# A change to a kernel

A Trainium2 kernel in raw Bass. Each change is traced through the code before it is run; then its result is given, and at the end why.

## The inputs

From the reference program:

~~~python
kernel_name = 'mk_decoder_preln_d2_seqx_r4_22b0cf'
~~~

The reference program's inputs, by name, type and shape:

~~~text
x: float32 [4, 1024, 256]
ctx_1024: float32 [4, 154, 256]
L0_attn_qkv_w: float32 [256, 768]
L0_attn_qkv_b: float32 [768]
L0_attn_w1_write: float32 [256, 64]
L0_attn_w2_write: float32 [256, 64]
L0_attn_w1_read: float32 [256, 64]
L0_attn_w2_read: float32 [256, 64]
L0_attn_kv_geo_w: float32 [256, 512]
L0_attn_out_w: float32 [256, 256]
L0_attn_out_b: float32 [256]
L0_attn_kv_gate: float32 []
L0_attn_mem_scale: float32 [16]
L0_attn_decay_logits: float32 [16]
L0_xattn_Wq: float32 [256, 256]
L0_xattn_bq: float32 [256]
L0_xattn_Wk: float32 [256, 256]
L0_xattn_bk: float32 [256]
L0_xattn_Wv: float32 [256, 256]
L0_xattn_bv: float32 [256]
L0_xattn_Wo: float32 [256, 256]
L0_xattn_bo: float32 [256]
L0_ffn_w1: float32 [1024, 256]
L0_ffn_conv_w: float32 [1024, 1, 3]
L0_ffn_conv_b: float32 [1024]
L0_ffn_w2: float32 [256, 1024]
L1_attn_w_in: float32 [768, 256]
L1_attn_b_in: float32 [768]
L1_attn_w_out: float32 [256, 256]
L1_attn_b_out: float32 [256]
L1_xattn_Wq: float32 [256, 256]
L1_xattn_bq: float32 [256]
L1_xattn_Wk: float32 [256, 256]
L1_xattn_bk: float32 [256]
L1_xattn_Wv: float32 [256, 256]
L1_xattn_bv: float32 [256]
L1_ffn_router_w: float32 [16, 256]
L1_ffn_router_bias: float32 [16]
L1_ffn_up_proj: float32 [16, 256, 128]
L1_ffn_gate_proj: float32 [16, 256, 128]
L1_ffn_down_proj: float32 [16, 128, 256]
L1_ffn_sh_gate: float32 [256, 256]
L1_ffn_sh_up: float32 [256, 256]
L1_ffn_sh_down: float32 [256, 256]
~~~

## The kernel

This version passes the check below. Parts that the changes do not touch are left out, as marked.

~~~python
import math
from contextlib import ExitStack
import numpy as np
import concourse.bass as bass
import concourse.mybir as mybir
F32 = mybir.dt.float32
BF16 = mybir.dt.bfloat16
U32 = mybir.dt.uint32
F32R = mybir.dt.float32r
ALU = mybir.AluOpType
ACT = mybir.ActivationFunctionType
AX = mybir.AxisListType
P = 128
B, T, D, S = 4, 1024, 256, 154
NT = T // P
KD = D // P
H, DH = 16, 16
# ... lines 18 to 21 left out
HALF = 512
# ... lines 23 to 29 left out
HID = 1024
NH = HID // P
# ... lines 32 to 36 left out
ROUND = 12582912.0
# ... lines 38 to 48 left out
    def up(self, name, *key, by=1):
        self.count[name] = self.count.get(name, 0) + by
        self.values[(name, *key)] = self.count[name]
        return self.sem(name), by
    def at(self, name, *key):
        return self.sem(name), self.values.get((name, *key), 1)
class Queue:
    def __init__(self, engine):
        self.engine, self.met = engine, {}
    def wait_ge(self, sem, value):
        if self.met.get(sem.name, 0) < value:
            self.met[sem.name] = value
            self.engine.wait_ge(sem, value)
class Area:
    def __init__(self, whole, words):
        self.whole, self.words, self.at = whole, words, 0
    def take(self, *shape, dtype=F32):
        n = math.prod(shape)
        words = n if dtype in (F32, F32R) else n // 2
        assert self.at + words <= self.words, (self.at + words, self.words)
        v = self.whole[:, self.at:self.at + words]
        self.at += words
        if dtype == BF16:
            v = v.bitcast(dtype)
        if len(shape) == 1:
            return v
        names = "abcde"[:len(shape)]
        sizes = dict(zip(names[1:], shape[1:]))
        return v.rearrange(f"p ({' '.join(names)}) -> p {' '.join(names)}", **sizes)
# ... lines 78 to 82 left out
def widen(ap, n):
    shape = list(ap.shape)
    shape[-1] = n
    return ap.broadcast_to(shape)
# ... lines 87 to 114 left out
def attention_plan(keys, causal, lead, extra):
# ... lines 116 to 131 left out
    def add(*pieces):
# ... lines 133 to 171 left out
def build_program(nc, io, known):
    ctx = ExitStack()
    with ctx:
        m = Marks(nc, ctx, known)
        up, at = m.up, m.at
        sb = lambda name, *shape, dtype=F32: ctx.enter_context(nc.sbuf_tensor(name, [P, *shape], dtype))
        queues = pe, act, dve, pool, sp = [Queue(e) for e in (nc.tensor, nc.scalar, nc.vector, nc.gpsimd, nc.sync)]
        psum = ctx.enter_context(nc.psum_tensor("psum", [P, 8, HALF], F32))
        bank = lambda k: psum[:, k, :]
        banks = lambda k, n: psum[:, k:k + n, :]
        flat_banks = lambda k, n: banks(k, n).rearrange("p a b -> p (a b)")
        resident = {}
# ... lines 184 to 186 left out
        ident = resident["ident"]
        ident_bf = sb("ident_bf", P, dtype=BF16)
        tri_bf = sb("tri_bf", 2 * P, dtype=BF16)
        ones = sb("ones", P)
        w1q = sb("w1q", KD, HID, dtype=BF16)
        w2q = sb("w2q", NH, D, dtype=BF16)
        wscale = sb("wscale", 8)
# ... lines 194 to 197 left out
        xn = sb("xn", NT, D)
# ... lines 199 to 201 left out
        small = sb("small", 488)
# ... lines 203 to 215 left out
        def own(ins, *event):
            name, *key = event or ("dve_step",)
            ins.then_inc(*up(name, *key))
            dve.wait_ge(m.sem(name), m.count[name])
# ... lines 220 to 223 left out
        PADDED = NH * (T + 2)
        setup = Area(work, words)
        w1f, w2f, tri = setup.take(KD, HID), setup.take(NH, D), setup.take(2 * P)
        both = ((w1f, w1q), (w2f, w2q))
        def setup_sync():
# ... lines 229 to 231 left out
            for name, t in resident.items():
                nc.sync.dma_start(t[tuple(slice(None) for _ in t.shape)], io["r_" + name]).then_inc(*up("constants_loaded", by=16))
# ... lines 234 to 267 left out
        def setup_scalar():
# ... lines 269 to 271 left out
            nc.scalar.activation(small[:, 16:32], resident["logits"][:, :], ACT.Sigmoid).then_inc(*up("decays"))
# ... lines 273 to 278 left out
        def norm_vector(tag, i):
            dve.wait_ge(m.sem("dve_step"), m.count.get("dve_step", 0))
# ... lines 281 to 284 left out
            dve.wait_ge(m.sem("dve_step"), m.count["dve_step"])
# ... lines 286 to 289 left out
            nc.vector.tensor_scalar(s2, variance_of(i0), LN_EPS, None, ALU.add).then_inc(*up("variance", tag, i0))
# ... lines 291 to 293 left out
            own(nc.vector.tensor_tensor(s1, s1, s2, ALU.mult))
            own(nc.vector.tensor_tensor(s0, s0, s1, ALU.add))
            own(nc.vector.tensor_scalar(s0, s0, 0.5, None, ALU.mult))
            own(nc.vector.reciprocal(rstd[:, i0:i0 + HT], s0))
            for j in range(i0, i0 + HT):
                nc.vector.tensor_scalar(xn[:, j, :], x[:, j, :], mv[:, 2 * j:2 * j + 1], rstd[:, j:j + 1],
                                        ALU.subtract, ALU.mult).then_inc(*up("normed", tag, j))
        def root_scalar(tag, half):
            s0, s1, s2 = root_parts(half * HT)
            act.wait_ge(*at("variance", tag, half * HT))
            nc.scalar.activation(s0, s2, ACT.Sqrt).then_inc(*up("root", tag, half * HT))
        def turn_tensor(tag, j):
            pe.wait_ge(*at("normed", tag, 2 * j + 1))
            for a in range(2):
                for k in range(KD):
                    ins = nc.tensor.transpose(bank(j)[:, (2 * a + k) * P:(2 * a + k + 1) * P],
                                              xn[:, 2 * j + a, k * P:(k + 1) * P], ident[:, :])
            ins.then_inc(*up("rows_turned", tag, j))
        def turn_scalar(tag, j):
            act.wait_ge(*at("rows_turned", tag, j))
            dst = xT[:, :, 1 + 2 * P * j:1 + 2 * P * (j + 1)].rearrange("p k (a c) -> p a k c", a=2)
            nc.scalar.copy(dst, bank(j).rearrange("p (a k c) -> p a k c", a=2, k=KD)).then_inc(*up("turned", tag, j))
# ... lines 316 to 324 left out
        area = Area(work, words)
        q_cut, k_cut = (area.take(STACK, KD, T, dtype=BF16) for _ in range(2))
        q_words, k_words = (work[:, n * STACK * KD * HALF:(n + 1) * STACK * KD * HALF].rearrange("p (j k t) -> p j k t", j=STACK, k=KD) for n in range(2))
        q_raw, k_raw, k_geo = q_words[:, 4:6], k_words[:, 1:3], k_words[:, 4:6]
        PAIRS_AT = area.at
        k_pair, q_pair = (area.take(SLOTS, 2, T, dtype=BF16) for _ in range(2))
        probs = area.take(4, 2, HALF)
        kept = area.take(HALF)
        top_rows = area.take(2, P, dtype=BF16)
        area.at = words - (NT + 2) * VW
        V_both = area.take(NT + 2, VW)
        V, V_ctx = V_both[:, 0:NT], V_both[:, NT:]
        heads_of = lambda v: v[:, :, 0:H * VP].rearrange("p i (h c) -> p i h c", c=VP)[:, :, :, 0:DH]
        V_heads, V_ctx_heads = heads_of(V), heads_of(V_ctx)
        o_rows, oT = xn[:, :, :], xT[:, :, 1:1 + T]
        area.at = STACK * KD * HALF
        ctx_cut = area.take(STACK, KD, S, dtype=BF16)
# ... lines 342 to 347 stand in the diff
        turned_write = area.take(3, T)
        prods = area.take(2 * NT, PAIRS, H)
        turned_read = area.take(3, T)
        lines_area = Area(work, words)
        lines_area.at = PAIRS_AT
        L, N = (lines_area.take(2 * NT, 6, H) for _ in range(2))
        lines_area.at = PAIRS_AT + 3 * T + 2 * NT * PAIRS * H
        LN = lines_area.take(2 * NT, 6, H)
# ... lines 356 to 371 stand in the diff
        E = area.take(2, S)
        ET = area.take(2, 2, P)
        TH = 2 * NT
        tops = small[:, 0:6 * TH].rearrange("p (two n) -> p two n", two=2)
        top_both = small[:, 328:328 + 2 * TH].rearrange("p (two n) -> p two n", two=2)
        inverse = small[:, 96:96 + TH]
        top_columns = small[:, 424:424 + PARTS * TH].bitcast(BF16).rearrange("p (two n) -> p two n", two=2)
        top_rest = small[:, 424 + PARTS * TH:424 + (PARTS + 1) * TH]
        LOADED = tuple(f"head_loaded_{j}" for j in range(2 * CROSS_SLOTS))
        ROWS_LANDED = tuple(f"top_rows_landed_{j}" for j in range(CROSS_SLOTS))
# ... lines 382 to 406 left out
        def heads_tensor(A, entered):
            a, ring = A.tag, A.ring()
            entered(pe)
            def take(*piece):
                place, freed = ring[piece]
                if freed:
                    pe.wait_ge(*at(*freed))
                return bank(place)
            for kind, *key in A.plan:
                if kind == "first":
# ... lines 417 to 423 left out
                    diagonal = A.causal and n == P and all(s0 == P * i for i, _, s0 in pieces)
                    for c, (i, part, s0) in enumerate(pieces):
                        masked = A.causal and s0 <= P * i < s0 + n and not diagonal
                        ins = nc.tensor.matmul(dst[:, c * n:(c + 1) * n], A.q_pair[0:ROWS, slot, h, P * i:P * (i + 1)], A.k_of(pair, h)[0:ROWS, s0:s0 + n],
                                               start=True, stop=not masked, skip_group_check=True)
                        if masked:
                            ins = nc.tensor.matmul(dst[:, c * n + P * i - s0:(c + 1) * n], ident_bf[:, :], tri_bf[:, 0:s0 + n - P * i],
                                                   start=False, stop=True, skip_group_check=True)
# ... lines 432 to 454 left out
                elif kind == "value":
# ... lines 456 to 461 left out
                    for par in range(2):
                        for h in range(2):
                            V_head = A.V[0:size, s, VP * (2 * pair + h):VP * (2 * pair + h) + HP]
                            rows = slice(HP * (2 * par + h), HP * (2 * par + h + 1))
                            if len(A.steps[s]) == 2:
                                part = [p for _, p, _ in A.steps[s]].index(par)
                                i0, _, many = A.steps[s][part]
                                moving = probs[0:size, A.number[(pair, s, part)] % 4, h, 0:P * many]
                                dst = bank(7)[rows, P * (i0 // 2):P * (i0 // 2 + many)]
                            else:
                                i0, _, tiles = A.steps[s][0]
# ... lines 473 to 488 left out
                elif kind == "top":
# ... lines 490 to 492 left out
                    nc.tensor.transpose(dst.bitcast(BF16)[0:PARTS * TH, 0:P], top_columns[:, pair % 2, :], ident_bf[:, :]).then_inc(*up("top_spun", a, pair))
# ... lines 494 to 502 left out
        def heads_scalar(A):
            a, ring = A.tag, A.ring()
            nc.scalar.activation(small[:, 420:421], ident[:, 0:1], ACT.Exp)
            for kind, *key in A.plan:
                if kind == "score":
# ... lines 508 to 512 left out
                    nc.scalar.activation(probs[0:size, n % 4, :, 0:P * many], banks(2 * (n % 2), 2)[0:size, :, 0:P * many],
                                         ACT.Exp, scale=DH ** -0.5).then_inc(*up("prob", a, n))
                elif kind == "gather":
# ... lines 516 to 519 left out
                    nc.scalar.copy(kept, bank(7)).then_inc(*up("gathered", a, pair))
                elif kind == "top":
# ... lines 522 to 525 left out
                    nc.scalar.copy(top_rows[0:PARTS * TH, pair % 2, :], bank(ring[(kind, *key)][0]).bitcast(BF16)[0:PARTS * TH, 0:P]).then_inc(*up("top_turned", a, pair))
                elif kind == "turn":
                    k, half = key
                    act.wait_ge(*at("out_spun", a, *key))
                    nc.scalar.copy(oT[:, k, HALF * half:HALF * (half + 1)], bank(ring[(kind, *key)][0])).then_inc(*up("out_turned", a, *key))
                elif kind == "context":
                    context_scalar(*key, bank(ring[(kind, *key)][0]))
        def heads_vector(A):
            a, ring = A.tag, A.ring()
            own(nc.vector.memset(tops, -3e38))
            for kind, *key in A.plan:
# ... lines 537 to 554 left out
                elif kind == "norm":
# ... lines 556 to 563 left out
                    nc.vector.tensor_tensor(out, src[:, :, :, 0:DH], spread(over, 3, DH), ALU.mult).then_inc(*up("normalised", a, pair))
        def heads_gpsimd(A):
            a = A.tag
            for kind, *key in A.plan:
                if kind == "top":
# ... lines 569 to 577 left out
                    nc.gpsimd.tensor_tensor(column(2), top_rest, column(1), ALU.subtract).then_inc(*up("top_cut", a, pair))
# ... lines 579 to 626 left out
        def out_vector(A, tag):
            dve.wait_ge(*at("filled", A.tag))
            for i in range(NT):
                dve.wait_ge(*at("out_projected", tag, i))
                nc.vector.tensor_tensor(x[:, i, :], x[:, i, :], bank(4 + i % 4)[:, 0:D], ALU.add).then_inc(*up("added", tag, i))
                dve.wait_ge(*at("added", tag, i))
                norm_vector(tag, i)
        def out_gpsimd(A, bias):
            nc.gpsimd.tensor_tensor(x[:, :, :], x[:, :, :], spread(bias, 1, NT), ALU.add).then_inc(*up("filled", A.tag))
# ... lines 636 to 651 left out
        def project_turned(out, w, k, tag, half):
            for a in range(KD):
                for j in (2 * half, 2 * half + 1):
                    pe.wait_ge(*at("turned", tag, j))
                ins = nc.tensor.matmul(out, w[:, a, P * k:P * (k + 1)], xT[:, a, 1 + HALF * half:1 + HALF * (half + 1)],
                                       start=(a == 0), stop=(a == KD - 1))
            return ins
        def gated_tensor():
# ... lines 660 to 670 left out
            for n, (name, k, half) in enumerate(in_units):
# ... lines 672 to 674 left out
                project_turned(bank(n % 4), w, k, "in", half).then_inc(*up("unit_projected_in", n))
# ... lines 676 to 704 left out
        def gated_scalar():
            for j in range(NT // 2):
                act.wait_ge(*at("points", j))
                nc.scalar.copy(lines[:, 2 * j:2 * j + 2, :].rearrange("p a c -> p (a c)"), bank(4 + j)).then_inc(*up("points_copied", j))
            for n, (name, k, half) in enumerate(in_units):
                if n == 4:
                    act.wait_ge(*at("norms_squared"))
                    nc.scalar.activation(s0, n2, ACT.Sqrt).then_inc(*up("norms"))
# ... lines 713 to 715 left out
                else:
                    dst, bias = {"q": (q_raw, "in_qb"), "k": (k_raw, "in_kb")}[name]
# ... lines 718 to 720 left out
            for i in range(NT):
                act.wait_ge(*at("values_projected", i))
                nc.scalar.copy(V_heads[:, i], bank(i % 4)[:, 0:D].rearrange("p (h d) -> p h d", d=DH))
                nc.scalar.copy(v_geo[:, i, :], bank(i % 4)[:, D:2 * D]).then_inc(*up("values_copied", i))
            for n in range(6):
                w, q = divmod(n, 3)
                act.wait_ge(*at("products_turned", n))
                nc.scalar.copy((turned_write, turned_read)[w][0:CR, q, :], flat_banks(4 + 2 * (n % 2), 2)[0:CR, :]).then_inc(*up("products_copied", n))
# ... lines 729 to 742 left out
        def keys_high(n):
            k, half = divmod(n, 2)
            act.wait_ge(*at("keys_full", n))
            nc.scalar.copy(half_of(k_cut[:, 0], k, half), raw_half(k_raw, k, half)).then_inc(*up("keys_high", n))
        def keys_middle(n):
            k, half = divmod(n, 2)
            act.wait_ge(*at("keys_rest", n))
            nc.scalar.copy(half_of(k_cut[:, 3], k, half), raw_half(k_raw, k, half)).then_inc(*up("keys_middle", n))
# ... lines 751 to 755 left out
        def double_queries(k, *event):
            nc.vector.tensor_copy(q_cut[:, 3:5, k], q_cut[:, 0:2, k])
            nc.vector.tensor_copy(q_cut[:, 5, k], q_cut[:, 0, k]).then_inc(*up(*event))
        def double_keys(cut, k, *event):
            nc.vector.tensor_copy(cut[:, 1:3, k], spread(cut[:, 0, k], 1, 2))
            nc.vector.tensor_copy(cut[:, 4, k], cut[:, 3, k]).then_inc(*up(*event))
        def gated_gpsimd():
# ... lines 763 to 774 left out
            nc.gpsimd.tensor_tensor(V_heads, V_heads, by_head(v_geo), ALU.add).then_inc(*up("values_ready_own"))
            pool.wait_ge(*at("values_ready_own"))
        def gated_vector():
# ... lines 778 to 820 left out
            nc.vector.tensor_tensor(read[:, :, 1:T], read[:, :, 1:T], turned_write[0:CR, :, 0:T - 1], ALU.mult).then_inc(*up("read_lines"))
            for n in range(4):
# ... lines 823 to 827 left out
                nc.vector.tensor_tensor(raw, raw, part, ALU.add).then_inc(*up("keys_full", n))
# ... lines 829 to 836 left out
            nc.vector.tensor_tensor(gate[:, :, :], bank(4)[:, 0:H * NT].rearrange("p (i h) -> p i h", h=H),
                                    spread(mem_decay[:, :], 1, NT), ALU.mult).then_inc(*up("gate_logits"))
            dve.wait_ge(*at("gate_sigmoid"))
            nc.vector.tensor_scalar(gate[:, :, :], gate[:, :, :], resident["kv_gate"][:, 0:1], None, ALU.mult).then_inc(*up("gate_ready"))
        def keys_rest(n):
# ... lines 842 to 844 left out
            nc.vector.tensor_tensor(raw, raw, half_of(k_cut[:, 0], k, half), ALU.subtract).then_inc(*up("keys_rest", n))
# ... lines 846 to 880 left out
        def context_gpsimd(n):
            pool.wait_ge(*at("context_copied", "own", n))
            if n == KD:
                bias = resident["cross_vb"][:, :].rearrange("p (h d) -> p h d", d=DH)
                nc.gpsimd.tensor_tensor(V_ctx_heads[:, 0], V_ctx_heads[:, 0], bias, ALU.add)
                size = CTX[1]
                nc.gpsimd.tensor_tensor(V_ctx_heads[0:size, 1], V_ctx_heads[0:size, 1], bias[0:size], ALU.add).then_inc(*up("values_ready_cross"))
            else:
                if n == 0:
                    pool_own(nc.gpsimd.memset(ctx_stacks[ROWS:MORE_ROWS], -1.0))
                nc.gpsimd.tensor_tensor(k_turn[:, n, 0], k_turn[:, n, 0], resident["cos"][:, 0:S], ALU.mult)
                pool_own(nc.gpsimd.tensor_tensor(k_turn[:, n, 1], k_turn[:, n, 1], resident["sin"][:, 0:S], ALU.mult))
                pool_own(nc.gpsimd.tensor_tensor(k_turn[:, n, 0], k_turn[:, n, 0], k_turn[:, n, 1], ALU.add))
# ... lines 894 to 903 left out
        def cross_tensor(half):
            for n in (2 * half, 2 * half + 1):
# ... lines 906 to 908 left out
                for j, w in enumerate(("cross_q", "cross_q_swapped")):
                    ins = project_turned(bank(cross_banks[n] + j), resident[w], k, "own", half)
                ins.then_inc(*up("cross_projected", n))
        def cross_scalar():
            for n, (k, half) in enumerate(cross_units):
                act.wait_ge(*at("cross_rotated", n))
                nc.scalar.copy(half_of(q_cut[:, 0], k, half), raw_half(q_raw, k, half)).then_inc(*up("cross_high", n))
# ... lines 916 to 918 left out
        def cross_middle(n):
            k, half = cross_units[n]
            act.wait_ge(*at("cross_rest", n))
            nc.scalar.copy(half_of(q_cut[:, 1], k, half), raw_half(q_raw, k, half)).then_inc(*up("cross_middle", n))
        def cross_vector():
            for n, (k, half) in enumerate(cross_units):
                dve.wait_ge(*at("cross_projected", n))
                for j, (bias, wave) in enumerate((("cross_qb", "cos"), ("cross_qb_swapped", "sin"))):
                    ins = nc.vector.scalar_tensor_tensor(out=rot[:, j, :], in0=bank(cross_banks[n] + j), scalar=resident[bias][:, k:k + 1],
                                                         in1=resident[wave][:, HALF * half:HALF * (half + 1)], op0=ALU.add, op1=ALU.mult)
                own(ins)
                own(nc.vector.tensor_tensor(raw_half(q_raw, k, half), rot[:, 0, :], rot[:, 1, :], ALU.add), "cross_rotated", n)
# ... lines 931 to 936 left out
        def cross_rest(n):
            k, half = cross_units[n]
            raw = raw_half(q_raw, k, half)
            dve.wait_ge(*at("cross_high", n))
            nc.vector.tensor_tensor(raw, raw, half_of(q_cut[:, 0], k, half), ALU.subtract).then_inc(*up("cross_rest", n))
        def cross_gpsimd():
            for n, (k, half) in enumerate(cross_units):
                pool.wait_ge(*at("cross_middle", n))
                nc.gpsimd.tensor_tensor(half_of(q_cut[:, 2], k, half), raw_half(q_raw, k, half), half_of(q_cut[:, 1], k, half), ALU.subtract) \
                    .then_inc(*up("cross_cut", n))
        def cross_queries(k):
# ... lines 948 to 1022 stand in the diff
                turn_scalar("feed", j)
# ... lines 1024 to 1075 stand in the diff
            for n, (name, k, half) in enumerate(second_units):
                if n < 4:
                    pe.wait_ge(*at("turned", "feed", 3))
                project_turned(bank(n), resident["qkv1"][:, :, second_parts[name][0]], k, "feed", half).then_inc(*up("second_projected", n))
            for i in range(NT):
                pe.wait_ge(*at("second_rest", i))
                project(bank(i)[:, 0:D], lambda k: x_tile("feed", i, k), resident["qkv1"][:, :, 2 * D:3 * D]).then_inc(*up("second_values", i))
        def second_scalar():
            for n, (name, k, half) in enumerate(second_units):
                _, bias, cut, _, parts = second_parts[name]
                act.wait_ge(*at("second_projected", n))
                nc.scalar.activation(half_of(cut[:, parts[0]], k, half), bank(n), ACT.Identity, bias=resident[bias][:, k:k + 1]).then_inc(*up("second_high", n))
# ... lines 1088 to 1090 left out
        def second_middle(n):
            name, k, half = second_units[n]
            _, _, cut, rest, parts = second_parts[name]
            act.wait_ge(*at("second_rest", n))
            nc.scalar.copy(half_of(cut[:, parts[1]], k, half), raw_half(rest, k, half)).then_inc(*up("second_middle", n))
        def second_vector():
            for n, (name, k, half) in enumerate(second_units):
                _, bias, cut, rest, parts = second_parts[name]
                dve.wait_ge(*at("second_high", n))
                nc.vector.scalar_tensor_tensor(out=raw_half(rest, k, half), in0=bank(n), scalar=resident[bias][:, k:k + 1],
                                               in1=half_of(cut[:, parts[0]], k, half), op0=ALU.add, op1=ALU.subtract).then_inc(*up("second_rest", n))
# ... lines 1102 to 1104 left out
            for i in range(NT):
                dve.wait_ge(*at("second_values", i))
                ins = nc.vector.tensor_tensor(V_heads[:, i], bank(i)[:, 0:D].rearrange("p (h d) -> p h d", d=DH),
                                              resident["second_vb"][:, :].rearrange("p (h d) -> p h d", d=DH), ALU.add)
                if i == 3:
                    second_doubles(3)
            ins.then_inc(*up("values_ready_second"))
        def second_doubles(group):
            name, k, _ = second_units[2 * group]
            dve.wait_ge(*at("second_cut", 2 * group + 1))
            if name == "q":
                double_queries(k, "second_queries", k)
            else:
                double_keys(k_cut, k, "second_keys", k)
        def second_gpsimd():
            pool.wait_ge(*at("fed", NT - 1))
            pool_own(nc.gpsimd.memset(k_pair[ROWS:MORE_ROWS], -1.0))
            pool.wait_ge(*at("normed", "feed", NT - 1))
            for n, (name, k, half) in enumerate(second_units):
                _, _, cut, rest, parts = second_parts[name]
                pool.wait_ge(*at("second_middle", n))
                nc.gpsimd.tensor_tensor(half_of(cut[:, parts[2]], k, half), raw_half(rest, k, half), half_of(cut[:, parts[1]], k, half), ALU.subtract) \
                    .then_inc(*up("second_cut", n))
        def second_queries(k):
            sp.wait_ge(*at("second_queries", k))
        def second_keys(k):
            sp.wait_ge(*at("second_keys", k))
        def second_banks_free(queue):
            queue.wait_ge(*at("values_ready_second"))
        wide_top, wide_sum = small[:, 400:408], small[:, 408:416]
        WSCALE = D ** -0.5
        def wide_tensor():
# ... lines 1137 to 1139 left out
            for mm in range(KD):
                for half in range(2):
                    for k in range(KD):
                        ins = nc.tensor.matmul(bank(n), resident["wide_q"][:, k, P * mm:P * (mm + 1)],
                                               xT[:, k, 1 + HALF * half:1 + HALF * (half + 1)], start=(k == 0), stop=(k == KD - 1))
# ... lines 1145 to 1155 left out
            for i in range(NT + 2):
# ... lines 1157 to 1163 left out
                if 0 <= i - 1 < NT:
# ... lines 1165 to 1169 left out
                    nc.tensor.transpose(t_bank[:, 0:P], E[:, j % 2, 0:P], ident[:, :])
                    nc.tensor.transpose(t_bank[0:CTX[1], P:2 * P], E[:, j % 2, P:S], ident[:, :]).then_inc(*up("wide_probs", j))
# ... lines 1172 to 1179 left out
            for j in range(NT // 2):
                turn_tensor("wide", j)
        def wide_scalar():
            n = 0
            for mm in range(KD):
                for half in range(2):
                    act.wait_ge(*at("wide_projected", n))
                    nc.scalar.activation(wide_qT[:, mm, HALF * half:HALF * (half + 1)], bank(n), ACT.Identity,
                                         bias=resident["wide_qb"][:, mm:mm + 1]).then_inc(*up("wide_copied", n))
# ... lines 1189 to 1193 left out
            for i in range(NT + 1):
# ... lines 1195 to 1200 left out
                if i:
# ... lines 1202 to 1206 left out
                    nc.scalar.copy(ET[0:CTX[1], j % 2, 1, :], bank(2 + j % 2)[0:CTX[1], P:2 * P]).then_inc(*up("wide_turned", j))
# ... lines 1208 to 1212 left out
        def wide_vector():
# ... lines 1214 to 1217 left out
            for i in range(NT + 2):
                if i < NT:
                    dve.wait_ge(*at("wide_scored", i))
                    own(nc.vector.tensor_reduce(wide_top[:, i:i + 1], bank(i % 2)[:, 0:S], AX.X, ALU.max))
                    nc.vector.tensor_scalar(wide_top[:, i:i + 1], wide_top[:, i:i + 1], -WSCALE, None, ALU.mult).then_inc(*up("wide_top", i))
                if i >= 2:
# ... lines 1224 to 1227 left out
                    nc.vector.scalar_tensor_tensor(out=x[:, j, :], in0=bank(4 + j % 2)[:, 0:D], scalar=wide_sum[:, j:j + 1], in1=x[:, j, :],
                                                   op0=ALU.mult, op1=ALU.add).then_inc(*up("wide_added", j))
# ... lines 1230 to 1232 left out
        rounded.at = PADDED
# ... lines 1234 to 1254 left out
        def expert_sync(b):
# ... lines 1256 to 1275 left out
            for half in range(2):
                i0, i1 = NT // 2 * half, NT // 2 * (half + 1)
                sp.wait_ge(*at("out_ready", i1 - 1))
                nc.sync.dma_start(io["out"][bass.ds(b, 1), P * i0:P * i1, :].rearrange("b (i p) d -> p (b i) d", p=P),
                                  xn[:, i0:i1, :]).then_inc(*up("out_stored", half, by=16))
# ... lines 1281 to 1358 left out
        def expert_scalar():
            act.wait_ge(*at("turned", "wide", 3))
            for half in range(2):
                cols = slice(HALF * half, HALF * (half + 1))
                nc.scalar.copy(x_high[:, :, cols], xT[:, :, 1 + cols.start:1 + cols.stop]).then_inc(*up("x_rounded", half))
            act.wait_ge(*at("best_gap"))
            nc.scalar.activation(pr[:, 1, :], pr[:, 0, :], ACT.Exp).then_inc(*up("best_exp"))
            for u in range(2 * LAST + 2):
                if u == 2:
                    act.wait_ge(*at("weights_turned"))
                    nc.scalar.copy(combT[0:NE, :], flat_banks(0, 2)[0:NE, :]).then_inc(*up("combine_turned"))
# ... lines 1370 to 1372 left out
                nc.scalar.activation(silu[:, u % 2, :], bank(2 * (u % 2)), ACT.Silu).then_inc(*up("unit_silu", u))
# ... lines 1374 to 1376 left out
                nc.scalar.copy(hid_high[:, u % 4, :], full[:, u % 2, :]).then_inc(*up("unit_rounded", u))
        def expert_vector():
# ... lines 1379 to 1389 left out
            nc.vector.tensor_tensor(pr[:, 0, :], best[:, :, 1], best[:, :, 0], ALU.subtract).then_inc(*up("best_gap"))
# ... lines 1391 to 1393 left out
            def unit(u):
# ... lines 1395 to 1403 left out
                if 1 <= e <= NE:
                    dve.wait_ge(*at(ROW_LOADED[e % 2], e))
                    nc.vector.tensor_tensor(value, value, row[e % 2][:, HALF * half:HALF * (half + 1)], ALU.mult).then_inc(*up("unit_full", u))
# ... lines 1407 to 1410 left out
                nc.vector.tensor_tensor(hid_low[:, u % 4, :], value, hid_high[:, u % 4, :].bitcast(F32), ALU.subtract).then_inc(*up("unit_ready", u))
# ... lines 1412 to 1423 left out
            nc.vector.tensor_tensor(comb, comb, onehot, ALU.add).then_inc(*up("combined"))
            for u in range(2, 2 * LAST + 2):
                unit(u)
            for i in range(NT):
                dve.wait_ge(*at("unit_down", 2 * LAST + i // 4))
                nc.vector.tensor_tensor(xn[:, i, :], x[:, i, :], expert_out[:, i, :], ALU.add).then_inc(*up("out_ready", i))
        own_heads, cross_heads, second_heads = (heads[tag] for tag in ("own", "cross", "second"))
        def tensor_program():
            for k in range(KD):
                for i, n in enumerate(CTX):
                    ins = nc.tensor.transpose(bank(7)[:, k * 256 + P * i:k * 256 + P * i + n], ctx_rows[0:n, i, P * k:P * (k + 1)], ident[0:n, 0:n])
            ins.then_inc(*up("context_turned"))
            for j in range(NT // 2):
                turn_tensor("in", j)
            gated_tensor()
            heads_tensor(own_heads, gated_banks_free)
            out_tensor(own_heads, "own", resident["out0"])
            turn_tensor("own", 0)
            turn_tensor("own", 1)
            cross_tensor(0)
            turn_tensor("own", 2)
            turn_tensor("own", 3)
# ... lines 1446 to 1452 left out
            for j in range(NT // 2):
                turn_tensor("second", j)
            wide_tensor()
            expert_tensor()
        def scalar_program():
            act.wait_ge(*at("context_turned"))
            nc.scalar.copy(ctxT[:, :, :], bank(7).rearrange("p (k s) -> p k s", k=KD)[:, :, 0:S]).then_inc(*up("context_columns"))
            root_scalar("in", 0)
            root_scalar("in", 1)
            for j in range(NT // 2):
                turn_scalar("in", j)
# ... lines 1464 to 1484 left out
            feed_vector()
            second_vector()
            heads_vector(second_heads)
            out_vector(second_heads, "second")
            wide_vector()
            expert_vector()
        def gpsimd_program():
            gated_gpsimd()
            out_gpsimd(own_heads, resident["out0_b"][:, :])
            heads_gpsimd(own_heads)
# ... lines 1495 to 1500 stand in the diff
            expert_gpsimd()
        def sync_program(b):
            heads_sync(own_heads, gated_queries, gated_keys)
            context_sync()
            heads_sync(cross_heads, cross_queries, None)
            heads_sync(second_heads, second_queries, second_keys)
            expert_sync(b)
        setup_sync()
        setup_tensor()
# ... lines 1510 to 1532 left out
def constants():
    f = 1.0 / 10000.0 ** (np.arange(0, DH, 2, dtype=np.float32) / DH)
    angle = np.outer(np.arange(T, dtype=np.float32), f)
# ... lines 1536 to 1546 left out
    return {"ident": np.eye(P, dtype=np.float32), "tri": tri, "iota": rows(np.arange(NE, dtype=np.float32)),
            "pair_spread": np.ascontiguousarray(np.repeat(pair_sum, DH, 2)), "cos": turned(cos), "sin": turned(sin)}
def kernel(**i):
# ... lines 1550 to 1555 left out
    columns = lambda v: np.ascontiguousarray(v.reshape(-1, P).T)
    swapped = lambda w: w.reshape(*w.shape[:-1], -1, 2)[..., ::-1].reshape(w.shape)
    logit = i[L0 + "decay_logits"]
    resident = {
        **constants(),
        "geo": tiles(np.concatenate([points(i[L0 + n]) for n in ("w1_write", "w2_write", "w1_read", "w2_read")], 1)),
        "qkv": tiles(i[L0 + "qkv_w"]), "in_qb": columns(i[L0 + "qkv_b"][0:D]), "in_kb": columns(i[L0 + "qkv_b"][D:2 * D]),
        "in_vb": rows(i[L0 + "qkv_b"][2 * D:]), "kv_geo": tiles(i[L0 + "kv_geo_w"]),
        "out0": tiles(i[L0 + "out_w"]), "out0_b": rows(i[L0 + "out_b"]),
# ... lines 1565 to 1573 left out
        "conv_w": tiles(i[F0 + "conv_w"].reshape(HID, 3)), "conv_b": tiles(i[F0 + "conv_b"].reshape(HID, 1)).reshape(P, NH),
# ... lines 1575 to 1601 left out
~~~

## The check

Each version is built for the chip and then run in the instruction-level simulator with its race detector on. The run must end, and the outputs must be finite and agree with the reference within bounds. A version can fail by a data race, a semaphore race, a deadlock, NaN or inf, wrong values, a read of memory that it has not written, or a refusal by the build. The simulator fills memory that was never written with NaN and refuses most reads of bytes that still belong to an earlier tile.

## Change 1, to the kernel above

~~~diff
--- before.py
+++ after.py
@@ -342,6 +342,7 @@
         ctx_stacks = area.take(H, S, dtype=BF16)
         k_turn = area.take(KD, 2, S)
         rot = area.take(2, HALF)
+        W1_AT = area.at
         area.at = PAIRS_AT
         q_more_pairs = area.take(CROSS_SLOTS, 2, T, dtype=BF16)
         area.at = PAIRS_AT
@@ -356,16 +357,13 @@
         n2, s0, s1, rn = (lines_area.take(2 * NT * H) for _ in range(4))
         area.at = PAIRS_AT + 2 * SLOTS * T
         key_gate = area.take(KD, T)
+        area.at = W1_AT
+        w1_wide = area.take(KD, HID)
         area.at = 0
-        hid_flat = area.take(NH * (T + 2))
-        hid = hid_flat.rearrange("p (m t) -> p m t", m=NH)
-        area.at = PADDED
+        hq = area.take(NH, T, dtype=BF16)
+        absolute, hi = area.take(2, T), area.take(T)
+        area.at = PAIRS_AT
         conv = area.take(NH, T)
-        whole = area.take(T)
-        xqT = area.take(KD, T, dtype=BF16)
-        diag = [area.take(NT, P) for _ in range(2)]
-        xqb = hid_flat[:, 0:NT * D // 2].bitcast(BF16).rearrange("p (i d) -> p i d", i=NT)
-        hq = hid_flat[:, 2 * (T + 2):2 * (T + 2) + NH * T // 2].bitcast(BF16).rearrange("p (m t) -> p m t", m=NH)
         area.at = 0
         wide_qT, wide_kT = area.take(KD, T), area.take(KD, S)
         wide_v = area.take(2, D)
@@ -948,75 +946,64 @@
             sp.wait_ge(*at("cross_doubled", k))
         def cross_banks_free(queue):
             queue.wait_ge(*at("cross_rotated", 3))
-        q_top, q_inv, q_scale = (small[:, 400 + NT * j:400 + NT * (j + 1)] for j in range(3))
-        hi = hid[:, 0, 0:T]
-        def rows_vector(columns, tag):
-            for i in range(NT):
-                ins = nc.vector.tensor_scalar(diag[tag][:, i, :], ident[:, :], columns[:, i:i + 1], None, ALU.mult)
-            ins.then_inc(*up("diagonals", tag))
-        def rows_tensor(tag):
-            pe.wait_ge(*at("diagonals", tag))
-            for i in range(NT):
-                ins = nc.tensor.matmul(flat_banks(6, 2)[:, P * i:P * (i + 1)], ones[:, :], diag[tag][:, i, :], start=True, stop=True)
-            ins.then_inc(*up("rows_spread", tag))
-        def rows_scalar(tag):
-            act.wait_ge(*at("rows_spread", tag))
-            nc.scalar.copy(whole, flat_banks(6, 2)).then_inc(*up("rows_ready", tag))
-        def quantiser(w_inverse):
-            own(nc.vector.tensor_scalar(q_top, q_top, 1e-5, None, ALU.max))
+        q_top, q_inv, q_scale, q_last = (small[:, 400 + NT * j:400 + NT * (j + 1)] for j in range(4))
+        hidden_banks = lambda mm: flat_banks(2 * (mm % 3), 2)
+        fed = lambda i: bank(2 + i // 2)[:, D * (i % 2):D * (i % 2 + 1)]
+        def quantiser(w_inverse, *event):
             own(nc.vector.reciprocal(q_scale, q_top))
-            own(nc.vector.tensor_scalar(q_scale, q_scale, 127.0, None, ALU.mult))
+            own(nc.vector.tensor_scalar(q_scale, q_scale, 127.0, None, ALU.mult), *event)
             own(nc.vector.tensor_scalar(q_inv, q_top, 1.0 / 127.0, w_inverse, ALU.mult, ALU.mult))
         def feed_tensor():
-            pe.wait_ge(*at("quantised"))
-            for k in range(KD):
+            for j in range(NT // 2):
+                turn_tensor("quantised", j)
+            pe.wait_ge(*at("weights_wide"))
+            for mm in range(NH):
+                if mm >= 3:
+                    pe.wait_ge(*at("convolved", mm - 3))
+                for half in range(2):
+                    ins = project_turned(bank(2 * (mm % 3) + half), w1_wide, mm, "quantised", half)
+                ins.then_inc(*up("hidden_projected", mm))
+            pe.wait_ge(*at("raised", NH - 2))
+            for i in range(NT):
+                ins = nc.tensor.transpose(flat_banks(0, 2)[:, P * i:P * (i + 1)], hi[:, P * i:P * (i + 1)], ident[:, :])
+            ins.then_inc(*up("tops_turned", 0))
+            pe.wait_ge(*at("activated", NH - 1))
+            for i in range(NT):
+                ins = nc.tensor.transpose(flat_banks(4, 2)[:, P * i:P * (i + 1)], conv[:, NH - 1, P * i:P * (i + 1)], ident[:, :])
+            ins.then_inc(*up("tops_turned", 1))
+            pe.wait_ge(*at("hidden_scale"))
+            for i in range(NT):
+                ins = nc.tensor.matmul(flat_banks(6, 2)[:, P * i:P * (i + 1)], widen(q_scale[:, i:i + 1], P), ident[:, :], start=True, stop=True)
+                if i % 4 == 3:
+                    ins.then_inc(*up("rows_spread", i // 4))
+            for mm in range(NH):
+                pe.wait_ge(*at(QUANTISED[mm % 2], mm))
                 for i in range(NT):
-                    ins = nc.tensor.transpose(bank(k).bitcast(BF16)[:, P * i:P * (i + 1)], xqb[:, i, P * k:P * (k + 1)], ident_bf[:, :])
-                ins.then_inc(*up("quantised_turned", k))
-            rows_tensor(0)
-            pe.wait_ge(*at("quantised_copied", KD - 1))
-            pe.wait_ge(*at("rows_ready", 0))
-            for n in range(2 * NH):
-                mm, half = divmod(n, 2)
-                if n >= 6:
-                    pe.wait_ge(*at("hidden", n - 6))
-                for k in range(KD):
-                    ins = nc.tensor.matmul(bank(n % 6), w1q[:, k, P * mm:P * (mm + 1)], xqT[:, k, HALF * half:HALF * (half + 1)],
-                                           start=(k == 0), stop=(k == KD - 1))
-                ins.then_inc(*up("hidden_projected", n))
-            pe.wait_ge(*at("raised", NH - 1))
-            for i in range(NT):
-                ins = nc.tensor.transpose(flat_banks(0, 2)[:, P * i:P * (i + 1)], hi[:, P * i:P * (i + 1)], ident[:, :])
-            ins.then_inc(*up("tops_turned"))
-            rows_tensor(1)
-            for mm in range(NH):
-                pe.wait_ge(*at("hidden_quantised", mm))
-                if mm == 0:
-                    pe.wait_ge(*at("rows_ready", 1))
-                for i in range(NT):
-                    ins = nc.tensor.matmul(bank(i)[:, 0:D], hq[:, mm, P * i:P * (i + 1)], w2q[:, mm, :],
-                                           start=(mm == 0), stop=(mm == NH - 1), skip_group_check=True)
+                    ins = nc.tensor.matmul(fed(i), hq[:, mm, P * i:P * (i + 1)], w2q[:, mm, :],
+                                           start=(mm == 0 and i % 2 == 0), stop=(mm == NH - 1), skip_group_check=True)
                     if mm == NH - 1:
                         ins.then_inc(*up("fed", i))
             for j in range(NT // 2):
                 turn_tensor("feed", j)
+        QUANTISED = ("even_quantised", "odd_quantised")
         def feed_scalar():
-            for k in range(KD):
-                act.wait_ge(*at("quantised_turned", k))
-                nc.scalar.copy(xqT[:, k, :], bank(k).bitcast(BF16)).then_inc(*up("quantised_copied", k))
-            rows_scalar(0)
-            w = resident["conv_w"]
+            nc.scalar.activation(small[:, 432:433], ident[:, 0:1], ACT.Silu)
+            for j in range(NT // 2):
+                turn_scalar("quantised", j)
             for mm in range(NH + 1):
                 if mm < NH:
-                    act.wait_ge(*at("hidden", 2 * mm + 1))
-                    nc.scalar.activation(conv[:, mm, :], hid[:, mm, 1:1 + T], ACT.Identity,
-                                         bias=resident["conv_b"][:, mm:mm + 1], scale=w[:, mm, 1:2]).then_inc(*up("middle", mm))
+                    act.wait_ge(*at("hidden_projected", mm))
+                    nc.scalar.activation(conv[:, mm, :], hidden_banks(mm), ACT.Identity, bias=resident["conv_b"][:, mm:mm + 1],
+                                         scale=resident["conv_w"][:, mm, 1:2]).then_inc(*up("middle", mm))
                 if mm:
                     act.wait_ge(*at("convolved", mm - 1))
                     nc.scalar.activation(conv[:, mm - 1, :], conv[:, mm - 1, :], ACT.Silu).then_inc(*up("activated", mm - 1))
+                if 0 < mm < NH:
                     act.wait_ge(*at("activated", mm - 1))
-                    nc.scalar.activation(hid[:, mm - 1, 0:T], conv[:, mm - 1, :], ACT.Abs).then_inc(*up("absolute", mm - 1))
-            rows_scalar(1)
+                    if mm >= 4:
+                        act.wait_ge(*at("raised", mm - 3))
+                    nc.scalar.activation(absolute[:, (mm - 1) % 2] if mm > 1 else hi, conv[:, mm - 1, :], ACT.Abs).then_inc(*up("absolute", mm - 1))
+            nc.scalar.activation(small[:, 432:433], ident[:, 0:1], ACT.Sqrt)
             root_scalar("feed", 0)
             root_scalar("feed", 1)
             for j in range(NT // 2):
@@ -1024,52 +1011,50 @@
         def feed_vector():
             dve.wait_ge(*at("normed", "cross", NT - 1))
             own(nc.vector.tensor_reduce(q_top, xn[:, :, :], AX.X, ALU.max, apply_absolute_value=True))
+            own(nc.vector.tensor_scalar(q_top, q_top, 1e-5, None, ALU.max))
             quantiser(wscale[:, 0:1])
             for i in range(NT):
                 ins = nc.vector.tensor_scalar(xn[:, i, :], xn[:, i, :], q_scale[:, i:i + 1], ROUND, ALU.mult, ALU.add)
             own(ins)
-            nc.vector.tensor_scalar(xqb, xn[:, :, :], ROUND, None, ALU.subtract).then_inc(*up("quantised"))
-            rows_vector(q_inv, 0)
-            dve.wait_ge(*at("quantised_copied", KD - 1))
-            dve.wait_ge(*at("rows_ready", 0))
-            for col in (0, T + 1):
-                nc.vector.memset(hid[:, :, col:col + 1], 0.0)
+            for i in range(NT):
+                nc.vector.tensor_scalar(xn[:, i, :], xn[:, i, :], ROUND, q_inv[:, i:i + 1], ALU.subtract, ALU.mult).then_inc(*up("normed", "quantised", i))
             w = resident["conv_w"]
-            for mm in range(NH + 2):
+            for mm in range(NH + 1):
                 if mm < NH:
-                    for half in range(2):
-                        n = 2 * mm + half
-                        dve.wait_ge(*at("hidden_projected", n))
-                        nc.vector.tensor_tensor(hid[:, mm, 1 + HALF * half:1 + HALF * (half + 1)], bank(n % 6),
-                                                whole[:, HALF * half:HALF * (half + 1)], ALU.mult).then_inc(*up("hidden", n))
-                if 1 <= mm <= NH:
-                    c = conv[:, mm - 1, :]
-                    dve.wait_ge(*at("middle", mm - 1))
-                    own(nc.vector.scalar_tensor_tensor(out=c, in0=hid[:, mm - 1, 0:T], scalar=w[:, mm - 1, 0:1], in1=c,
+                    c, h = conv[:, mm, :], hidden_banks(mm)
+                    dve.wait_ge(*at("middle", mm))
+                    own(nc.vector.scalar_tensor_tensor(out=c[:, 1:T], in0=h[:, 0:T - 1], scalar=w[:, mm, 0:1], in1=c[:, 1:T],
                                                        op0=ALU.mult, op1=ALU.add))
-                    nc.vector.scalar_tensor_tensor(out=c, in0=hid[:, mm - 1, 2:2 + T], scalar=w[:, mm - 1, 2:3], in1=c,
-                                                   op0=ALU.mult, op1=ALU.add).then_inc(*up("convolved", mm - 1))
-                if mm == 2:
-                    dve.wait_ge(*at("absolute", 0))
-                if mm > 2:
+                    nc.vector.scalar_tensor_tensor(out=c[:, 0:T - 1], in0=h[:, 1:T], scalar=w[:, mm, 2:3], in1=c[:, 0:T - 1],
+                                                   op0=ALU.mult, op1=ALU.add).then_inc(*up("convolved", mm))
+                if mm >= 3:
                     dve.wait_ge(*at("absolute", mm - 2))
                     if mm > 3:
                         dve.wait_ge(*at("raised", mm - 3))
-                    nc.vector.tensor_tensor(hi, hi, hid[:, mm - 2, 0:T], ALU.max).then_inc(*up("raised", mm - 2))
-            dve.wait_ge(*at("tops_turned"))
-            own(nc.vector.tensor_reduce(q_top, flat_banks(0, 2).rearrange("p (i b) -> p i b", i=NT), AX.X, ALU.max))
-            quantiser(wscale[:, 1:2])
-            rows_vector(q_scale, 1)
-            dve.wait_ge(*at("rows_ready", 1))
+                    nc.vector.tensor_tensor(hi, hi, absolute[:, (mm - 2) % 2], ALU.max).then_inc(*up("raised", mm - 2))
+            dve.wait_ge(*at("tops_turned", 0))
+            own(nc.vector.tensor_reduce(q_last, flat_banks(0, 2).rearrange("p (i b) -> p i b", i=NT), AX.X, ALU.max))
+            dve.wait_ge(*at("tops_turned", 1))
+            own(nc.vector.tensor_reduce(q_top, flat_banks(4, 2).rearrange("p (i b) -> p i b", i=NT), AX.X, ALU.max, apply_absolute_value=True))
+            own(nc.vector.scalar_tensor_tensor(out=q_top, in0=q_last, scalar=1e-5, in1=q_top, op0=ALU.max, op1=ALU.max))
+            quantiser(wscale[:, 1:2], "hidden_scale")
+            dve.wait_ge(*at("rows_spread", 1))
             for mm in range(NH):
-                own(nc.vector.tensor_tensor(conv[:, mm, :], conv[:, mm, :], whole, ALU.mult))
-                nc.vector.tensor_scalar(hq[:, mm, :], conv[:, mm, :], ROUND, ROUND, ALU.add, ALU.subtract) \
-                    .then_inc(*up("hidden_quantised", mm))
+                ins = nc.vector.tensor_tensor(conv[:, mm, :], conv[:, mm, :], flat_banks(6, 2), ALU.mult)
+                if mm % 2:
+                    ins.then_inc(*up("hidden_scaled", mm))
+                else:
+                    own(ins)
+                    nc.vector.tensor_scalar(hq[:, mm, :], conv[:, mm, :], ROUND, ROUND, ALU.add, ALU.subtract).then_inc(*up(QUANTISED[0], mm))
             for i in range(NT):
                 dve.wait_ge(*at("fed", i))
-                own(nc.vector.scalar_tensor_tensor(out=x[:, i, :], in0=bank(i)[:, 0:D], scalar=q_inv[:, i:i + 1], in1=x[:, i, :],
+                own(nc.vector.scalar_tensor_tensor(out=x[:, i, :], in0=fed(i), scalar=q_inv[:, i:i + 1], in1=x[:, i, :],
                                                    op0=ALU.mult, op1=ALU.add))
                 norm_vector("feed", i)
+        def feed_gpsimd():
+            for mm in range(1, NH, 2):
+                pool.wait_ge(*at("hidden_scaled", mm))
+                nc.gpsimd.tensor_scalar(hq[:, mm, :], conv[:, mm, :], ROUND, ROUND, ALU.add, ALU.subtract).then_inc(*up(QUANTISED[1], mm))
         second_units = [(name, k, half) for k in range(KD) for name in ("k", "q") for half in range(2)]
         second_parts = {"q": (slice(0, D), "second_qb", q_cut, q_raw, (0, 1, 2)), "k": (slice(D, 2 * D), "second_kb", k_cut, k_raw, (0, 3, 5))}
         def second_tensor():
@@ -1495,6 +1480,8 @@
             cross_gpsimd()
             out_gpsimd(cross_heads, resident["cross_ob"][:, :])
             heads_gpsimd(cross_heads)
+            nc.gpsimd.tensor_copy(w1_wide, w1q[:, :, :]).then_inc(*up("weights_wide"))
+            feed_gpsimd()
             second_gpsimd()
             out_gpsimd(second_heads, resident["out1_b"][:, :])
             heads_gpsimd(second_heads)
~~~

### Trace

1. The diff, in order.
- Layout: `W1_AT` is recorded after `rot`; `w1_wide` (KD×HID F32) goes there; `hq`, `absolute`, `hi` go from word 0; `conv` moves to `PAIRS_AT`; `hid`, `whole`, `xqT`, `diag`, `xqb` disappear.
- Helpers: `q_last` is small[424:432]; `hidden_banks` uses bank pairs 0-1, 2-3, 4-5; `fed(i)` packs two tiles per bank in banks 2..5; `quantiser` takes an event.
- `feed_tensor`: turns `xn`, projects with `w1_wide`, transposes the maxima, spreads `q_scale` to banks 6-7, projects down into `fed(i)`.
- `feed_scalar`: dummy activations at small[432], turns, middle tap from PSUM, Silu, Abs.
- `feed_vector`: dequantises `xn`, side taps from PSUM, raises, two reductions, scaling, residual.
- `feed_gpsimd` and the `w1_wide` copy join the Pool program.

2. Does the layout overlap live data? Indices up to 5 in `q_cut` and `k_cut` imply STACK of at least 6; the constant's line is left out. With 6, each takes 6·2·512 = 6144 words, so `PAIRS_AT` is 12288. From 6144, `ctx_cut` adds 924, `ctx_stacks` 1232, `k_turn` 616 and `rot` 1024: `W1_AT` is 9940 and `w1_wide` ends at 11988. `hq` is 0..4096, `absolute` ends at 6144, `hi` at 7168. `conv` is 12288..20480; the former `diag` ended at 8208+8192+1024+1024+2048 = 20496. The new buffers are disjoint and fit.

3. Can the early Pool write of `w1_wide` hit a reader? Its words are old `k_cut` slots 3..5, used by the own heads. Pool has already run `cross_gpsimd`, with `pool.wait_ge(*at("cross_middle", n))`, which follows the cross projections and hence the own output. The context buffers and `rot` end at 9940. PE waits `weights_wide` before reading.

4. Quantised rows. DVE clamps `q_top`, scales and rounds `xn`, owns the last step, then writes `(xn - ROUND) * q_inv` with `normed` per tile. `turn_tensor("quantised", j)` waits tile 2j+1 and fills bank j; `turn_scalar` copies to `xT`. `project_turned` waits `turned` 0,1 for half 0 and 2,3 for half 1, so mm=0 enters banks 0,1 after their copies. Scaling each token before a linear projection equals the removed `whole` multiply. The transposes read `xn` before `norm_vector("feed", i)` rewrites it, because DVE waits `fed`.

5. Convolution banks: mm=0 uses 0-1, mm=3 reuses them after `convolved 0`, mm=7 uses 2-3 after `convolved 4`. ACT reads first; DVE waits `middle`, so the two do not read one bank together. DVE takes one PSUM input. Left tap c[1:T] from h[0:T-1], right tap c[0:T-1] from h[1:T]: zero padding is reproduced. The first tap is owned before the second.

6. Is the `absolute` ring safe, and does it deadlock? ACT mm=1 writes `hi`; mm=2 slot 1 (row 1); mm=3 slot 0 (row 2); mm=4 slot 1 after `raised 1`; mm=7 slot 0 after `raised 4`. DVE mm=3 raises row 1, mm=4 row 2, mm=8 row 6. At ACT mm=4, `raised 1` needs only `middle 3`, `convolved 3` and `absolute 1`, all issued earlier. At mm=7 `raised 4` comes from DVE mm=6. No cycle; row 7 enters through the second transpose with absolute value.

7. Maxima and scale. PE waits `raised 6` before transposing `hi` into banks 0-1; DVE reaches it after `convolved 7`. It waits `activated 7` before banks 4-5. `q_top` combines both with the clamp. `hidden_scale` covers the owned `q_scale`. With ident as moving operand, out[m,n] = q_scale[n], the wanted row. Whether a zero-step stationary operand has any builder limit the Trainium skill does not say; `widen` belongs to the old code. Small[424:432] and [432] lie in `top_columns`, whose cross readers are finished.

8. Rounding: DVE scales every row; even rows raise `even_quantised`, odd rows pass to Pool by `hidden_scaled` and raise `odd_quantised`. Each counter has one incrementing engine and values 1..4. Pool operands are SBUF only. The later `k_pair` memset over `conv` waits `fed` 7, which follows all `hq` production.

9. Does packing two tiles clear the wrong partial sum? For mm=0, i=0 has start True in bank 2, clearing the bank's bits; i=1 has start False on columns 256..511, finds them clear and overwrites. For mm=3 both accumulate. The PSUM page of the Trainium skill describes exactly this legal form, so the sums are right. The bank is also free at entry: `hidden_scale` follows the reductions of banks 4-5, and `activated 7` follows the reads of 2-3.

10. Does the last trip separate reader from writer by bank? At mm=7, PE issues i=0 into bank 2, columns 0..255, with `ins.then_inc(*up("fed", i))`: `fed` becomes 1. Its next instruction is i=1 into bank 2, columns 256..511, with no wait. DVE executes `dve.wait_ge(*at("fed", i))` for i=0, satisfied at 1, and reads `in0=fed(i)`, bank 2, columns 0..255. Nothing orders that read with the i=1 write. The columns differ, but the bank and all four quadrants are shared.

11. Does another wait close it? DVE's preceding wait is `rows_spread 1`, before the down projection. `own` waits DVE itself. PE's mm=7 wait, `odd_quantised`, comes before i=0. A 256-column matmul streams for about 107 ns warm, so the read can begin during i=1. The removed `bank(i)[:, 0:D]` gave each tile its own bank. The Trainium skill's PSUM page says a TensorE write and a VectorE read in one bank and quadrant collide even on disjoint columns. The pairs (2,3), (4,5), (6,7) repeat the shape.

12. The next use: `turn_tensor("feed", 2)` enters bank 2 after `normed` 5, past the reads of tiles 0..3. This place is ordered.

13. Weighing: arithmetic, layout, ring and counters close. The remaining fault is the unordered PE write of odd `fed` tiles beside the DVE read of even ones in the same bank. A data race by PSUM bank conflict is forecast; the doubt is whether disjoint columns of one bank are reported.

Verdict before the run: it fails with a data race (chance of passing: 38 in 100).

### Result

The version failed with a data race.

~~~text
PsumBankConflict: PSUM bank conflict (core 0): DVE READ(psum) and the earlier PE WRITE(psum) both use PSUM bank 2, partitions 0-31, and nothing orders them: the earlier instruction is PE instruction #1712 and engine DVE is only synchronized with PE instructions through #1711.
Prior Instruction I-2437 :  PE Matmult out=[dt.float32@psum_set+1280:[[4096, 128], [1, 256]]] in=[dt.bfloat16@w2q_set+1792:[[2048, 128], [1, 256]], dt.bfloat16@work_set+7296:[[53808, 128], [1, 128]]] start_tensor_calc=False stop_tensor_calc=True tile_size=(128, 128) tile_position=(0, 0)  update:S[fed]++1
Current Instruction I-7297 : DVE TensorScalarPtr wait:S[fed]>=1 out=[dt.float32@x_set:[[2048, 128], [1, 256]]] in=[dt.float32@psum_set+1024:[[4096, 128], [1, 256]], dt.float32@small_set+408:[[488, 128], [1, 1]], dt.float32@x_set:[[2048, 128], [1, 256]]] op0=AluOpType.mult reverse0=False op1=AluOpType.add reverse1=False apply_transpose=False is_tensor_scalar_addr=False is_scalar_tensor_tensor=True is_tensor_tensor_scan=False negate_second_output=False  update:S[dve_step]++1
~~~

## Trying a fix

Step 10 found this fault: I-2437, PE #1712, writes tile 1 at psum+1280; I-7297 reads tile 0 at psum+1024, ordered only through #1711. The repair tried here makes each DVE read wait for its bank's odd tile.

~~~diff
--- before.py
+++ after.py
@@ -1048,5 +1048,5 @@
                     nc.vector.tensor_scalar(hq[:, mm, :], conv[:, mm, :], ROUND, ROUND, ALU.add, ALU.subtract).then_inc(*up(QUANTISED[0], mm))
             for i in range(NT):
-                dve.wait_ge(*at("fed", i))
+                dve.wait_ge(*at("fed", i + 1 - i % 2))
                 own(nc.vector.scalar_tensor_tensor(out=x[:, i, :], in0=fed(i), scalar=q_inv[:, i:i + 1], in1=x[:, i, :],
                                                    op0=ALU.mult, op1=ALU.add))
~~~

Tiles 0 and 1 now wait for `fed` 2, and likewise 4, 6 and 8, so both matmuls of a bank precede its first read. PE issues all eight last-trip matmuls without waiting for this loop, so no cycle arises, and `fed` keeps one incrementing engine. The feed turns enter banks 2 and 3 only after `normed` 5 and 7. The remaining risk is a second fault in the later program that the stop hid. Chance of passing: 88 in 100.

The patched version passed the check.

The run confirms that waiting for each bank's odd tile clears the conflict, and no hidden second fault shows in the check; the patched version was not run on a chip. The patch cures the fault. It gives up only the chance to read an even tile while PE writes its odd neighbour, which was the fault itself. The packing of two tiles per bank stays.

## Why change 1 failed

The deciding rule is the one that step 11 names: a TensorE write and a VectorE read of one bank and quadrant collide even on disjoint columns. When they overlap in time, the chip raises `PSUM_COLLISION` and the reader mostly gets wrong data, so the result can be wrong on a chip too (not run). Before the change, `bank(i)[:, 0:D]` gave each tile its own bank.

The trace in hindsight. The forecast was right. Step 10 decided it, and step 11 supplied the disjoint-column rule; both hold. The result settles the doubt left in step 13: the checker does report disjoint columns of one bank.

Step 2's layout rested on a STACK of 6, inferred because the constant is left out; the message's `work_set+7296` fits `hq` at word 0 (7 × 1024 + 128, in BF16 elements), which does not depend on STACK. Step 7 left the zero-step stationary operand open; the build accepted it, and the patched version passed with it. The trace named no second fault, and the run of the patched version showed none.

To carry over. When a change packs two tiles into one PSUM bank, check that every access to one of them is ordered, before or after, against each access by another engine to the same bank and quadrant, reads included. Disjoint columns do not separate two engines; different quadrants do.
